# A change to a kernel

A Trainium2 kernel in Tile for eight cores. Each change is traced through the code before it is run; then its result is given, and at the end why.

## The inputs

From the reference program:

~~~python
kernel_name = 'mk_adj_resnorm_d1_adj_r2_fb550d'
_drawn_inputs = setup_float32
def setup_float32(seed: int=0):
    np.random.seed(seed)
    _w = jnp.asarray
    def _rec_inputs():
        import jax
        import jax.numpy as jnp
        _gk = jax.random.key(0)
        x = 7.22e-05 + 1 * jax.random.normal(jax.random.fold_in(_gk, 1), (2048, 512), jnp.float32)
        _w = (1.0 + jnp.arange(2048, dtype=jnp.float32)) ** (-0.5)
        _w = _w / _w.mean()
        _pij = jnp.clip(0.000976562 * _w[:, None] * _w[None, :], 0.0, 1.0)
        _a = jax.random.uniform(jax.random.fold_in(_gk, 2), (2048, 2048)) < _pij
        _a = jnp.logical_or(_a, jnp.swapaxes(_a, -1, -2))
        _a = jnp.logical_or(_a, jnp.eye(2048, dtype=bool))
        _af = _a.astype(jnp.float32)
        _d = jnp.maximum(_af.sum(-1), 1.0) ** (-0.5)
        _af = _af * _d[..., :, None] * _d[..., None, :]
        adj = _af
        return (x, adj)
    x, adj = _rec_inputs()
    def _L0_gnn_setup():
        import jax, jax.numpy as jnp
        import numpy as np
        N = 4096
        D = 512
        def adjacent_mat(adj):
            adj = adj + jnp.eye(adj.shape[0], dtype=adj.dtype)
            deg = jnp.sum(adj, axis=1)
            dinv = jnp.where(deg > 0, deg ** (-0.5), 0.0).astype(adj.dtype)
            return dinv[:, None] * adj * dinv[None, :]
        key = jax.random.key(0)
        k1, k2 = jax.random.split(key)
        x = jax.random.normal(k1, (N, D), dtype=jnp.float32)
        Coefficient2 = 1e-08 * jnp.ones((N, N), dtype=jnp.float32)
        A = jax.random.uniform(k2, (N, N), dtype=jnp.float32)
        return {'x': x, 'Coefficient2': Coefficient2, 'A': A}
    _L0_gnn_all = _L0_gnn_setup()
    _L0_gnn_in = {k: v for k, v in _L0_gnn_all.items() if k in ()}
    del _L0_gnn_all
    return {'x': x, 'adj': adj}
def setup_float32(seed=0):
    import zlib
    import numpy as np
    out = dict(_drawn_inputs(seed))
    spreads = {}
    factors = {}
    for name, (base, spread) in spreads.items():
        noise = np.random.default_rng([zlib.crc32(name.encode()), seed]).standard_normal(out[name].shape)
        drawn = base * np.exp(spread * noise) if base else spread * noise
        out[name] = jnp.asarray(drawn.astype(out[name].dtype))
    for name, factor in factors.items():
        out[name] = (out[name] * factor).astype(out[name].dtype)
    return out
def setup_inputs():
    return {k: jnp.asarray(v).astype(jnp.bfloat16) for k, v in setup_float32(0).items()}
~~~

## The kernel

This version passes the check below.

~~~python
import concourse.bass as bass
import concourse.tile as tile
from concourse import libnrt, mybir
from concourse.masks import make_identity
BF = mybir.dt.bfloat16
F32 = mybir.dt.float32
ALU = mybir.AluOpType
ACTF = mybir.ActivationFunctionType
AX = mybir.AxisListType
ET = mybir.EngineType
N, D, R, P, M = 2048, 512, 256, 128, 2
H = D // 2
G = [list(range(8))]
SYNC = mybir.DependencyInfo(mybir.DependencyClass.Sync, mybir.DependencyReason.DATA)
def input_shard_spec():
    return {"adj": (("core_a", "core_b", "hbm"), None)}
def kernel(tc, ins, outs):
    nc = tc.nc
    x, adj, out = ins["x"], ins["adj"], outs[0]
    with (
        tc.sbuf_pool(name="sbuf", bufs=1) as sb,
        tc.psum_pool(name="pst", bufs=4) as pst,
        tc.psum_pool(name="ps", bufs=1) as ps,
    ):
        T = lambda shape, dt, name: sb.tile(shape, dt, name=name)
        xp = [[T([P, 8, H], BF, f"x{h}{m}") for m in range(M)] for h in range(2)]
        ar = [T([P, N], BF, f"ar{m}") for m in range(M)]
        ac = [T([P, 8, R], BF, f"ac{m}") for m in range(M)]
        at = [T([P, 8, R], BF, f"at{m}") for m in range(M)]
        s = [T([P, 8, R], BF, f"s{m}") for m in range(M)]
        sd = [[T([P, R], BF, f"sd{m}{r}") for r in range(8)] for m in range(M)]
        NP = 24
        part = T([P, NP], F32, "part")
        pall = T([P, 8, NP], F32, "pall")
        w = [[T([P, H], BF, f"w{m}{h}") for h in range(2)] for m in range(M)]
        wall = [[T([P, 8, H], BF, f"wall{m}{h}") for h in range(2)] for m in range(M)]
        o = [T([P, D], BF, f"o{m}") for m in range(M)]
        oall = [T([P, 8, D], BF, f"oall{m}") for m in range(M)]
        xv = x[:, :].rearrange("(r m p) d -> m p r d", p=P, m=M)
        shared = [pall[:]] + [a[:] for a in ac] + [wall[m][h][:] for m in range(M) for h in range(2)]
        shared += [oall[m][:] for m in range(M)]
        with (
            tc.collective(replica_groups=G, shared_outs=shared, sems=9) as cc,
            tc.manual_schedule(engines={ET.PE, ET.DVE, ET.Activation, ET.SP, ET.Pool}),
        ):
            def gather(dst, src, i):
                inc = cc.remote_dma_broadcast_einops(dst, src, remote_sem=cc.sems[i], repeat="R p f -> S p R f")
                cc.wait_inc(cc.sems[i], inc, acquire=[dst])
            def swap(m):
                inc = cc.remote_dma_broadcast_einops(
                    ac[m][:],
                    ar[m][:].rearrange("p (s f) -> p s f", s=8),
                    remote_sem=cc.sems[7 + m],
                    rearrange="R p S f -> S p R f",
                )
                trig = cc.triggers[-1]
                cc.wait_inc(cc.sems[7 + m], inc, acquire=[ac[m][:]])
                return trig
            def loadx(h, m, r0, r1):
                return nc.sync.dma_start(out=xp[h][m][:, r0:r1, :], in_=xv[m][:, r0:r1, h * H : (h + 1) * H])
            def after(inst, dep):
                tc.add_manual_dep(inst.ins, dep.ins.name, SYNC, reason="order of the DMA queue")
            PIECES = [(0, 0, 1024), (0, 1024, 2048), (1, 0, 1024), (1, 1024, 1536), (1, 1536, 2048)]
            for m, c0, c1 in PIECES:
                nc.sync.dma_start(out=ar[m][:, c0:c1], in_=adj[m * P : (m + 1) * P, c0:c1])
            pid_v = nc.vector.partition_id()
            pid_t = nc.tensor.partition_id()
            dz = T([P, 512], BF, "dz")
            nc.vector.memset(dz[:], 0.0)
            ones = T([P, 1], BF, "ones")
            nc.vector.memset(ones[:], 1.0)
            eps = T([P, 1], F32, "eps")
            nc.vector.memset(eps[:], 1e-5)
            warm = T([P, 1], F32, "warm")
            nc.scalar.activation(warm[:], eps[:], ACTF.Sqrt)
            ident = T([P, P], BF, "ident")
            make_identity(nc, ident[:])
            ident2 = T([P, P], BF, "ident2")
            nc.vector.tensor_scalar_mul(ident2[:], ident[:], 2.0)
            z = [[None, None], [None, None]]
            z[0] = [ps.tile([P, 512], F32, name=f"z0{m}", tag=f"z0{m}") for m in range(M)]
            dps = ps.tile([P, 512], F32, name="dps", tag="dps")
            def dummy(n, cols=512):
                for _ in range(n):
                    nc.tensor.matmul(dps[:, 0:cols], dz[:, 0:P], dz[:, 0:cols], start=True, stop=True)
            cp = ps.tile([P, M, 16], F32, name="cp", tag="cp")
            junk = T([P, 512], BF, "junk")
            rp = T([P, M, 8], F32, "rp")
            pts = [[pst.tile([P, 4, R], BF, name="pt", tag="pt") for hf in range(2)] for m in range(M)]
            def colsum(m, k0, k1):
                for k in range(k0, k1):
                    nc.tensor.matmul(
                        cp[:, m, k : k + 1], ar[m][:, k * P : (k + 1) * P], ones[:], start=True, stop=True
                    )
            def transp(m, k0, k1, par):
                for k in range(k0, k1):
                    if k % 2 in par:
                        nc.tensor.transpose(
                            pts[k % 2][k // 8][:, k // 2 % 4, m * P : (m + 1) * P],
                            ar[m][:, k * P : (k + 1) * P],
                            ident[:],
                        )
            def rowsum(m, c0, c1, i):
                mid = (c0 + c1) // 2
                a = nc.vector.reduce_sum(part[:, 16 + 4 * m + i : 17 + 4 * m + i], ar[m][:, c0:mid], AX.X)
                nc.scalar.activation(
                    junk[:, 0 : c1 - mid], ar[m][:, mid:c1], ACTF.Copy, accum_out=rp[:, m, i : i + 1]
                )
                return a
            nc.vector.memset(rp[:], 0.0)
            nc.vector.memset(part[:], 0.0)
            dummy(4)
            colsum(0, 0, 8)
            transp(0, 0, 8, (0, 1))
            rowsum(0, 0, 1024, 0)
            colsum(0, 8, 16)
            transp(0, 8, 16, (0, 1))
            rowsum(0, 1024, 2048, 1)
            g0 = nc.vector.tensor_copy(part[:, 0:16], cp[:, 0, :])
            colsum(1, 0, 8)
            transp(1, 0, 8, (0,))
            rowsum(1, 0, 1024, 0)
            colsum(1, 8, 12)
            rowsum(1, 1024, 1536, 1)
            colsum(1, 12, 16)
            g1 = rowsum(1, 1536, 2048, 2)
            nc.vector.tensor_tensor(part[:, 0:16], part[:, 0:16], cp[:, 1, :], ALU.add)
            nc.vector.tensor_tensor(
                part[:, 16:24], part[:, 16:24], rp[:].rearrange("p m c -> p (m c)")[:, 0:8], ALU.add
            )
            transp(1, 8, 16, (0,))
            transp(1, 0, 16, (1,))
            swap(0)
            gather(pall[:], part[:], 0)
            after(loadx(0, 0, 0, 3), g0)
            after(loadx(0, 0, 3, 8), g1)
            dummy(5)
            def add(eng, m, hf):
                q = slice(hf * 4, hf * 4 + 4)
                return eng.tensor_tensor(s[m][:, q, :], pts[m][hf][:], ac[m][:, q, :], ALU.add)
            def diag(m):
                blk = s[m][:, bass.ds(pid_v, 1), m * P : (m + 1) * P].rearrange("p o f -> p (o f)")
                nc.vector.tensor_tensor(blk, blk, ident2[:], ALU.add)
            def copy_at(m, hf):
                nc.scalar.copy(at[m][:, hf * 4 : hf * 4 + 4, :], pts[m][hf][:])
            add(nc.vector, 0, 0)
            ga = add(nc.vector, 0, 1)
            diag(0)
            after(swap(1), ga)
            for q in [(0, 1, 0, 4), (0, 1, 4, 8), (1, 0, 0, 4), (1, 0, 4, 8), (1, 1, 0, 4), (1, 1, 4, 8)]:
                l = loadx(*q)
                if q == (0, 1, 0, 4):
                    after(l, ga)
            copy_at(0, 0)
            copy_at(0, 1)
            csum = T([P, 16], F32, "csum")
            rsum = T([P, 8, M], F32, "rsum")
            deg = T([P, 16], F32, "deg")
            dcl = T([P, 16], F32, "dcl")
            msk = T([P, 16], F32, "msk")
            sq = T([P, 16], F32, "sq")
            dinv = T([P, 8, M], F32, "dinv")
            dmy = T([P, M], F32, "dmy")
            nc.vector.reduce_sum(csum[:], pall[:, :, 0:16].rearrange("p r k -> p k r"), AX.X)
            nc.vector.reduce_sum(rsum[:], pall[:, :, 16:24].rearrange("p r (m c) -> p r m c", m=M), AX.X)
            nc.vector.scalar_tensor_tensor(
                deg[:], csum[:], 2.0, rsum[:].rearrange("p r m -> p (r m)"), ALU.add, ALU.add
            )
            nc.vector.tensor_scalar_max(dcl[:], deg[:], 1e-30)
            nc.scalar.activation(sq[:], dcl[:], ACTF.Sqrt)
            nc.vector.tensor_single_scalar(msk[:], deg[:], 0.0, ALU.is_gt)
            nc.vector.reciprocal(sq[:], sq[:])
            nc.vector.tensor_tensor(dinv[:].rearrange("p r m -> p (r m)"), msk[:], sq[:], ALU.mult)
            ACT_K = {(0, 7), (1, 3), (1, 7)}
            def scale(m, rs):
                for r in rs:
                    d = dinv[:, r, m : m + 1]
                    if (m, r) in ACT_K:
                        nc.scalar.mul(sd[m][r][:], s[m][:, r, :], d)
                    else:
                        nc.vector.tensor_scalar_mul(sd[m][r][:], s[m][:, r, :], d)
            scale(0, range(8))
            copy_at(1, 0)
            add(nc.vector, 1, 0)
            add(nc.vector, 1, 1)
            diag(1)
            scale(1, range(8))
            copy_at(1, 1)
            nc.vector.tensor_copy(dmy[:], dinv[:, bass.ds(pid_v, 1), :].rearrange("p o m -> p (o m)"))
            def mm1(z, m, h, mm):
                for r in range(8):
                    nc.tensor.matmul(
                        z[:, 0:H],
                        sd[mm][r][:, m * P : (m + 1) * P],
                        xp[h][mm][:, r, :],
                        start=(mm == 0 and r == 0),
                        stop=(mm == 1 and r == 7),
                    )
            def evac(z, m, h):
                if m == 0:
                    nc.scalar.mul(w[m][h][:], z[:, 0:H], dmy[:, m : m + 1])
                else:
                    nc.vector.tensor_scalar_mul(w[m][h][:], z[:, 0:H], dmy[:, m : m + 1])
                gather(wall[m][h][:], w[m][h][:], 1 + 2 * h + m)
            for mm in range(M):
                for r in range(8):
                    for m in range(M):
                        nc.tensor.matmul(
                            z[0][m][:, 0:H],
                            sd[mm][r][:, m * P : (m + 1) * P],
                            xp[0][mm][:, r, :],
                            start=(mm == 0 and r == 0),
                            stop=(mm == 1 and r == 7),
                        )
            for m in range(M):
                evac(z[0][m], m, 0)
            z[1] = [pst.tile([P, 512], F32, name=f"z1{m}", tag="pt") for m in range(M)]
            for m in range(M):
                for mm in range(M):
                    mm1(z[1][m], m, 1, mm)
                evac(z[1][m], m, 1)
            y = [[pst.tile([P, H], F32, name=f"y0{h}", tag="pt") for h in range(2)]]
            y.append([ps.tile([P, H], F32, name=f"y1{h}", tag=f"z0{h}") for h in range(2)])
            def mm2(m, h):
                for mm in range(M):
                    for r in range(8):
                        nc.tensor.matmul(
                            y[m][h][:],
                            at[mm][:, r, m * P : (m + 1) * P],
                            wall[mm][h][:, r, :],
                            start=(mm == 0 and r == 0),
                            stop=False,
                        )
                nc.tensor.matmul(
                    y[m][h][:],
                    ident[:],
                    xp[h][m][:, bass.ds(pid_t, 1), :].rearrange("p o f -> p (o f)"),
                    start=False,
                    stop=True,
                )
            st = [T([P, 2, 6], F32, f"st{m}") for m in range(M)]
            def norm(m):
                mv = T([P, 2], F32, f"mv{m}")
                sd_ = T([P, 1], F32, f"std{m}")
                rs = T([P, 1], F32, f"rs{m}")
                nb = T([P, 1], F32, f"nb{m}")
                nc.vector.bn_aggr(mv[:], st[m][:])
                nc.scalar.activation(sd_[:], mv[:, 1:2], ACTF.Sqrt, bias=eps[:])
                nc.vector.reciprocal(rs[:], sd_[:])
                nc.vector.tensor_scalar(nb[:], mv[:, 0:1], rs[:], -1.0, ALU.mult, ALU.mult)
                nc.scalar.activation(o[m][:, 0:H], y[m][0][:], ACTF.Identity, bias=nb[:], scale=rs[:])
                nc.vector.tensor_scalar(o[m][:, H:D], y[m][1][:], mv[:, 0:1], rs[:], ALU.subtract, ALU.mult)
            ov = out[:, :].rearrange("(r m p) d -> m p r d", r=8, m=M)
            for m in range(M):
                for h in range(2):
                    mm2(m, h)
                    nc.vector.bn_stats(st[m][:, h, :], y[m][h][:])
                norm(m)
            for arm in tc.SwitchCoreId([ET.Pool, ET.SP]):
                base = arm.logical - arm.logical % 8
                ph = lambda r: libnrt.logical_to_physical_core_id(base + r, arm.node_id_4)
                mask = lambda r: libnrt.get_dma_mask_from_physical(ph(r), ph(0))
                if arm.logical == base:
                    total = sum(bin(mask(r)).count("1") for r in range(1, 8))
                    for m in range(M):
                        nc.sync.dma_start(out=ov[m][:, 0, :], in_=o[m][:])
                        cc.wait_inc(cc.sems[5 + m], total, acquire=[oall[m][:]])
                        nc.sync.dma_start(out=ov[m][:, 1:8, :], in_=oall[m][:, 1:8, :])
                else:
                    r = arm.logical - base
                    dst = libnrt.PhysicalAddress.from_phys(ph(0), arm.node_id_4)
                    for m in range(M):
                        cc.remote_dma(
                            oall[m][:, r, :],
                            o[m][:],
                            remote_sem=cc.sems[5 + m],
                            pid=dst.pnc,
                            routing_id=dst.rid,
                            dma_engine_mask=mask(r),
                        )
~~~

## The check

Each version is built for the chip and then run in the instruction-level simulator with its race detector on. The run must end, and the outputs must be finite and agree with the reference within bounds. A version can fail by a data race, a semaphore race, a deadlock, NaN or inf, wrong values, a read of memory that it has not written, or a refusal by the build. The simulator fills memory that was never written with NaN and refuses most reads of bytes that still belong to an earlier tile. Tile gives a tile its slot at its first write; tiles of one tag take their slots in the order in which the code first writes them, while other ready work may be reordered; a deadlock over slots is found when the kernel is built. The race detector takes semaphore waits and drains, with what follows from them, as order. Queue order serves between TensorE's matmuls and transposes, except in the row-tile case below; on another engine it does not order a compute instruction's write after an earlier compute instruction's read, whatever the distance. It also counts as data races, when nothing orders them, two engines on one PSUM bank and 32-partition quadrant, reads included; two matmuls from different row tiles of one tiling mode into one bank and quadrant; and two Pool instructions in which different Q7 cores both read or both write the same 16 partitions, the cores being counted from each operand's start partition. A wait on an engine's compute instruction covers its earlier compute instructions. Most reads of SBUF or PSUM bytes last written under another tensor's name are refused, padding included.

## Change 1, to the kernel above

~~~diff
--- before.py
+++ after.py
@@ -29,7 +29,7 @@
         at = [T([P, 8, R], BF, f"at{m}") for m in range(M)]
         s = [T([P, 8, R], BF, f"s{m}") for m in range(M)]
         sd = [[T([P, R], BF, f"sd{m}{r}") for r in range(8)] for m in range(M)]
-        NP = 24
+        NP = 32
         part = T([P, NP], F32, "part")
         pall = T([P, 8, NP], F32, "pall")
         w = [[T([P, H], BF, f"w{m}{h}") for h in range(2)] for m in range(M)]
@@ -63,8 +63,6 @@
             PIECES = [(0, 0, 1024), (0, 1024, 2048), (1, 0, 1024), (1, 1024, 1536), (1, 1536, 2048)]
             for m, c0, c1 in PIECES:
                 nc.sync.dma_start(out=ar[m][:, c0:c1], in_=adj[m * P : (m + 1) * P, c0:c1])
-            pid_v = nc.vector.partition_id()
-            pid_t = nc.tensor.partition_id()
             dz = T([P, 512], BF, "dz")
             nc.vector.memset(dz[:], 0.0)
             ones = T([P, 1], BF, "ones")
@@ -85,7 +83,6 @@
                     nc.tensor.matmul(dps[:, 0:cols], dz[:, 0:P], dz[:, 0:cols], start=True, stop=True)
             cp = ps.tile([P, M, 16], F32, name="cp", tag="cp")
             junk = T([P, 512], BF, "junk")
-            rp = T([P, M, 8], F32, "rp")
             pts = [[pst.tile([P, 4, R], BF, name="pt", tag="pt") for hf in range(2)] for m in range(M)]
             def colsum(m, k0, k1):
                 for k in range(k0, k1):
@@ -102,14 +99,12 @@
                         )
             def rowsum(m, c0, c1, i):
                 mid = (c0 + c1) // 2
-                a = nc.vector.reduce_sum(part[:, 16 + 4 * m + i : 17 + 4 * m + i], ar[m][:, c0:mid], AX.X)
+                a = nc.vector.reduce_sum(part[:, 16 + 8 * m + i : 17 + 8 * m + i], ar[m][:, c0:mid], AX.X)
                 nc.scalar.activation(
-                    junk[:, 0 : c1 - mid], ar[m][:, mid:c1], ACTF.Copy, accum_out=rp[:, m, i : i + 1]
+                    junk[:, 0 : c1 - mid], ar[m][:, mid:c1], ACTF.Copy, accum_out=part[:, 20 + 8 * m + i : 21 + 8 * m + i]
                 )
                 return a
-            nc.vector.memset(rp[:], 0.0)
             nc.vector.memset(part[:], 0.0)
-            dummy(4)
             colsum(0, 0, 8)
             transp(0, 0, 8, (0, 1))
             rowsum(0, 0, 1024, 0)
@@ -118,17 +113,13 @@
             rowsum(0, 1024, 2048, 1)
             g0 = nc.vector.tensor_copy(part[:, 0:16], cp[:, 0, :])
             colsum(1, 0, 8)
-            transp(1, 0, 8, (0,))
             rowsum(1, 0, 1024, 0)
             colsum(1, 8, 12)
             rowsum(1, 1024, 1536, 1)
             colsum(1, 12, 16)
             g1 = rowsum(1, 1536, 2048, 2)
             nc.vector.tensor_tensor(part[:, 0:16], part[:, 0:16], cp[:, 1, :], ALU.add)
-            nc.vector.tensor_tensor(
-                part[:, 16:24], part[:, 16:24], rp[:].rearrange("p m c -> p (m c)")[:, 0:8], ALU.add
-            )
-            transp(1, 8, 16, (0,))
+            transp(1, 0, 16, (0,))
             transp(1, 0, 16, (1,))
             swap(0)
             gather(pall[:], part[:], 0)
@@ -143,9 +134,9 @@
                 nc.vector.tensor_tensor(blk, blk, ident2[:], ALU.add)
             def copy_at(m, hf):
                 nc.scalar.copy(at[m][:, hf * 4 : hf * 4 + 4, :], pts[m][hf][:])
+            pid_v = nc.vector.partition_id()
             add(nc.vector, 0, 0)
-            ga = add(nc.vector, 0, 1)
-            diag(0)
+            ga = add(nc.gpsimd, 0, 1)
             after(swap(1), ga)
             for q in [(0, 1, 0, 4), (0, 1, 4, 8), (1, 0, 0, 4), (1, 0, 4, 8), (1, 1, 0, 4), (1, 1, 4, 8)]:
                 l = loadx(*q)
@@ -162,13 +153,14 @@
             dinv = T([P, 8, M], F32, "dinv")
             dmy = T([P, M], F32, "dmy")
             nc.vector.reduce_sum(csum[:], pall[:, :, 0:16].rearrange("p r k -> p k r"), AX.X)
-            nc.vector.reduce_sum(rsum[:], pall[:, :, 16:24].rearrange("p r (m c) -> p r m c", m=M), AX.X)
+            nc.vector.reduce_sum(rsum[:], pall[:, :, 16:32].rearrange("p r (m c) -> p r m c", m=M), AX.X)
             nc.vector.scalar_tensor_tensor(
                 deg[:], csum[:], 2.0, rsum[:].rearrange("p r m -> p (r m)"), ALU.add, ALU.add
             )
             nc.vector.tensor_scalar_max(dcl[:], deg[:], 1e-30)
             nc.scalar.activation(sq[:], dcl[:], ACTF.Sqrt)
             nc.vector.tensor_single_scalar(msk[:], deg[:], 0.0, ALU.is_gt)
+            diag(0)
             nc.vector.reciprocal(sq[:], sq[:])
             nc.vector.tensor_tensor(dinv[:].rearrange("p r m -> p (r m)"), msk[:], sq[:], ALU.mult)
             ACT_K = {(0, 7), (1, 3), (1, 7)}
@@ -181,8 +173,8 @@
                         nc.vector.tensor_scalar_mul(sd[m][r][:], s[m][:, r, :], d)
             scale(0, range(8))
             copy_at(1, 0)
-            add(nc.vector, 1, 0)
-            add(nc.vector, 1, 1)
+            add(nc.gpsimd, 1, 0)
+            add(nc.gpsimd, 1, 1)
             diag(1)
             scale(1, range(8))
             copy_at(1, 1)
@@ -238,6 +230,7 @@
                     start=False,
                     stop=True,
                 )
+            pid_t = nc.tensor.partition_id()
             st = [T([P, 2, 6], F32, f"st{m}") for m in range(M)]
             def norm(m):
                 mv = T([P, 2], F32, f"mv{m}")
~~~

### Trace

1. The diff in order.
 - `NP = 32`: `part` becomes [128,32] F32, `pall` [128,8,32] F32.
 - `pid_v` and `pid_t` move later; both keep their names and engines.
 - `rp` and its memset go, with the final `part[:, 16:24]` add.
 - `rowsum`: the DVE sum goes to column 16+8m+i, and the ScalarE accumulator output to column 20+8m+i of `part`.
 - `dummy(4)` before the first `colsum` goes; `dummy(5)` stays.
 - `transp(1, 0, 8, (0,))` and `transp(1, 8, 16, (0,))` merge into `transp(1, 0, 16, (0,))` after all `colsum` calls.
 - `add(nc.gpsimd, 0, 1)`, `add(nc.gpsimd, 1, 0)`, `add(nc.gpsimd, 1, 1)` replace DVE adds; operands `s[m]`, `pts[m][hf]`, `ac[m]`.
 - `diag(0)` moves after the `msk` instruction.
 - `rsum` reads `pall[:, :, 16:32]`.

2. Column arithmetic of `part`. For m=0, i runs 0,1: DVE columns 16,17 and ScalarE columns 20,21. For m=1, i runs 0,1,2: DVE 24,25,26 and ScalarE 28,29,30. The greatest slice end is 31, within 32. Columns 18,19,22,23,27,31 keep the zero from `nc.vector.memset(part[:], 0.0)`. Columns 0:16 receive `g0` and then the add of `cp[:, 1, :]`. The row sum of m is therefore spread over 16+8m to 23+8m, with no column shared by the two engines.

3. Does the receiving reduction match? `pall[:, :, 16:32].rearrange("p r (m c) -> p r m c", m=M)` gives c=8, so m=0 takes 16:24 and m=1 takes 24:32. Output `rsum` is [P,8,2]. `deg` flattens it as r*2+m, the same index as k in `csum` (block k of 128 rows is r=k//2, m=k%2). The shapes and values agree. `gather` uses full `part[:]` and `pall[:]`, both 32 wide; the growth in space is 32 bytes for `part` and 256 for `pall` per partition, less 64 for `rp`.

4. Does the ScalarE write into `part` race with DVE writes? The columns differ by bytes, and the memset to all of `part` precedes both in code; the dependency tracking puts a wait between the memset and the ScalarE accumulator write. In SBUF disjoint columns written by DVE and ScalarE are no conflict. The gather reads `part[:]` after all of them, so its waits cover DVE and ScalarE. Under `manual_schedule` each engine keeps code order, and semaphores still come from tracked accesses. No fault is found here.

5. The removed dummies. `dummy(4)` wrote `dps` and nothing reads `dps`; `dummy(5)` remains, reading `dz`, which is memset. No wait is needed by anyone else.

6. Transposes merged. Before: even k of 0..7, then even k of 8..15, then odd k of 0..15. After: even k 0,2,..,14 then odd 1,3,..,15. Target of k=0 is `pts[0][0][:, 0, 128:256]`; of k=8, `pts[0][1][:, 0, 128:256]`, where the index is `pts[k % 2][k // 8]`. The set of targets is unchanged. First writes of tag `pt` happen in `transp(0, 0, 8, (0, 1))`: k=0 takes `pts[0][0]`, k=1 `pts[1][0]`, and k=8, 9 the others; four slots in all, as before.

7. The adds on Pool. `add(eng, m, hf)` is
 `return eng.tensor_tensor(s[m][:, q, :], pts[m][hf][:], ac[m][:, q, :], ALU.add)`.
 Here `pts` comes from `pst.tile([P, 4, R], BF, name="pt", tag="pt")`, and `pst` is `tc.psum_pool(name="pst", bufs=4)`. So in0 of `add(nc.gpsimd, 0, 1)` is `pts[0][1][:]`, a PSUM tile of 4*256*2 = 2048 bytes, one bank. Question: is that operand legal for Pool? The Trainium skill's PSUM page states that GpSimd can neither read nor write PSUM, and that an instruction on it with a PSUM operand fails the compiler back end's verifier with "GPSIMD Instructions cannot access PSUM". The call names the engine explicitly as `nc.gpsimd`, not `nc.any`, so nothing can reroute it to another engine. The same holds for `pts[1][0]` and `pts[1][1]` in the other two calls. Does any line first copy `pts` to SBUF? `copy_at` writes `at[m]`, but `add` does not read `at`; it reads `pts[m][hf][:]`. No such copy stands between. All three instructions carry an operand that their engine has no port for.

8. The remaining moves. `pid_v` is set before `diag(0)`, its first use, and before the `dmy` copy. `pid_t` is assigned before any call of `mm2`, which runs in the last loop; the closure looks the name up at the call, so it is bound by then. `diag(0)` now comes after `msk` but before `scale(0, range(8))`, so `s[0]` has its diagonal in time; its read of `s[0]`, with the dynamic block of r, depends on the DVE add and the Pool add, both earlier in code. `after(swap(1), ga)` keeps a valid instruction handle from `add`.

9. Weighing. The row-sum rework, the transposes and the moved identifiers hold up in values and order. The adds on Pool read PSUM on every path, with no condition around them, so the refusal comes at build, ahead of any run in which ordering or values could matter. The expectation is that the build turns the kernel down at the first `add(nc.gpsimd, 0, 1)`.

Verdict before the run: the build refuses it (chance of passing: 2 in 100).

### Result

The version was refused by the build.

~~~text
ValueError: I-270 (InstTensorTensor): ins[0], tensor 'pt_176', is in PSUM, which the Pool engine (nc.gpsimd) cannot read or write, and the compiler refuses it. Issue this instruction on nc.vector or nc.scalar, or give it a tensor in SBUF
~~~

## Trying a fix

Step 7 found it. `pt_176` in the message is likely `pts[0][1]`, in0 of `add(nc.gpsimd, 0, 1)`. The repair can give all three Pool adds an engine that reads PSUM; `nc.vector` does so without an SBUF copy or a moved `copy_at`.

~~~diff
--- before.py
+++ after.py
@@ -137,5 +137,5 @@
             pid_v = nc.vector.partition_id()
             add(nc.vector, 0, 0)
-            ga = add(nc.gpsimd, 0, 1)
+            ga = add(nc.vector, 0, 1)
             after(swap(1), ga)
             for q in [(0, 1, 0, 4), (0, 1, 4, 8), (1, 0, 0, 4), (1, 0, 4, 8), (1, 1, 0, 4), (1, 1, 4, 8)]:
@@ -174,6 +174,6 @@
             scale(0, range(8))
             copy_at(1, 0)
-            add(nc.gpsimd, 1, 0)
-            add(nc.gpsimd, 1, 1)
+            add(nc.vector, 1, 0)
+            add(nc.vector, 1, 1)
             diag(1)
             scale(1, range(8))
~~~

No compute instruction on Pool then names a `pst` tile, and each add has one PSUM input, which VectorE may take. The later `diag(0)`, the 32-column `part` and the merged transposes stay. The refusal could have hidden a fault in them, such as the ScalarE accumulator writes into `part`, but their columns are disjoint and the gather follows all of them. `pall` grows by only 256 bytes per partition, so a pass is likely. Chance of passing: 93 in 100.

The patched version passed the check.

The pass confirms the cause: with all three adds on `nc.vector`, no Pool compute instruction names a `pst` tile. The patch cures the fault for the check and gives up the change's move of these adds to Pool. The row-sum rework, merged transposes and later `diag(0)` passed together with it; no run tested any of them alone, and the patched version was not run on a chip. The code offers another repair that would keep the adds on Pool: `copy_at(m, hf)` writes the same block of `pts[m][hf]` to `at[m]` in SBUF, so the add could read that block once each `copy_at` stands before its add.

## Why change 1 failed

GpSimd can neither read nor write PSUM: the build's message says it, and so does the Trainium skill's PSUM page. Before the change the engine protected these lines, since every `add` ran on `nc.vector`, which can read PSUM and here takes one tensor from it, the other input being in SBUF.

On a chip. The build refuses this version, so no program exists and nothing reaches a chip.

The trace in hindsight. The forecast of a refusal was right, and step 7 decided it.

Step 6 is false in one place. It puts all four first writes of tag `pt` in `transp(0, 0, 8, (0, 1))`, but that call covers only k=0 to 7 and so first writes `pts[0][0]` and `pts[1][0]`; k=8 and k=9 belong to `transp(0, 8, 16, (0, 1))`, which first writes the other two. The four slots and the unchanged set of targets stand. Step 8 says that `mm2` runs in the last loop; the `tc.SwitchCoreId` loop comes after it, but `pid_t` is still bound before any call of `mm2`.

The refusal at build settled only the operand; the order and values of the row-sum columns in steps 2 to 4 were not run in that version. The patch leaves those lines unchanged, and the patched version passed with them.

To carry over. When a change moves an instruction to `nc.gpsimd`, trace each operand to its pool: one from a PSUM pool is refused, so the instruction either stays on an engine that reads PSUM or takes an SBUF copy that is written before the Pool instruction reads it.
